# A change to a kernel

A Trainium2 kernel in Tile for eight cores. Each change is traced through the code before it is run; then its result is given, and at the end why.

## The inputs

From the reference program:

~~~python
kernel_name = 'mk_metaformer_d1_conv_nchw128_r4_de9199'
_drawn_inputs = setup_float32
def setup_float32(seed: int=0):
    np.random.seed(seed)
    _w = jnp.asarray
    def _rec_inputs():
        import jax
        import jax.numpy as jnp
        _gk = jax.random.key(0)
        x = -7.109e-05 + 0.9999 * jax.random.normal(jax.random.fold_in(_gk, 1), (8, 32, 64, 64), jnp.float32)
        return x
    x = _rec_inputs()
    def _L0_conv_setup():
        import jax, jax.numpy as jnp
        import numpy as np
        HEADS = 4
        DIM_HEAD = 32
        LN_EPS = 1e-05
        key = jax.random.key(0)
        k1, k2, k3 = jax.random.split(key, 3)
        B, C, T, F = (8, 32, 64, 64)
        hidden = HEADS * DIM_HEAD
        x = jax.random.normal(k1, (B, C, T, F), dtype=jnp.float32)
        w_qkv = jax.random.normal(k2, (hidden * 3, C), dtype=jnp.float32) * (1.0 / np.sqrt(C))
        b_qkv = jnp.zeros((hidden * 3,), dtype=jnp.float32)
        w_out = jax.random.normal(k3, (C, hidden), dtype=jnp.float32) * (1.0 / np.sqrt(hidden))
        b_out = jnp.zeros((C,), dtype=jnp.float32)
        g_ln = jnp.ones((C,), dtype=jnp.float32)
        return {'x': x, 'w_qkv': w_qkv, 'b_qkv': b_qkv, 'w_out': w_out, 'b_out': b_out, 'g_ln': g_ln}
    _L0_conv_all = _L0_conv_setup()
    _L0_conv_in = {k: v for k, v in _L0_conv_all.items() if k in ('w_qkv', 'b_qkv', 'w_out', 'b_out', 'g_ln')}
    del _L0_conv_all
    def _L0_ffn_setup():
        import jax, jax.numpy as jnp
        import numpy as np
        B, N, D, C, E, K = (8, 2048, 32, 32, 8, 2)
        key = jax.random.key(0)
        k0, k1, k2 = jax.random.split(key, 3)
        x = jax.random.normal(k0, (B, N, D), dtype=jnp.float32)
        router_w = jax.random.normal(k1, (D, E), dtype=jnp.float32) * 0.05
        router_b = jnp.zeros((E,), dtype=jnp.float32)
        expert_w = jax.random.normal(k2, (E, D, C), dtype=jnp.float32) * (1.0 / np.sqrt(D))
        expert_b = jnp.zeros((E, C), dtype=jnp.float32)
        return {'x': x, 'router_w': router_w, 'router_b': router_b, 'expert_w': expert_w, 'expert_b': expert_b}
    _L0_ffn_all = _L0_ffn_setup()
    _L0_ffn_in = {k: v for k, v in _L0_ffn_all.items() if k in ('router_w', 'router_b', 'expert_w', 'expert_b')}
    del _L0_ffn_all
    return {'x': x, 'L0_conv_w_qkv': _L0_conv_in['w_qkv'], 'L0_conv_b_qkv': _L0_conv_in['b_qkv'], 'L0_conv_w_out': _L0_conv_in['w_out'], 'L0_conv_b_out': _L0_conv_in['b_out'], 'L0_conv_g_ln': _L0_conv_in['g_ln'], 'L0_ffn_router_w': _L0_ffn_in['router_w'], 'L0_ffn_router_b': _L0_ffn_in['router_b'], 'L0_ffn_expert_w': _L0_ffn_in['expert_w'], 'L0_ffn_expert_b': _L0_ffn_in['expert_b']}
def setup_float32(seed=0):
    import zlib
    import numpy as np
    out = dict(_drawn_inputs(seed))
    spreads = {'L0_conv_b_qkv': (0.0, 2.0),
     'L0_conv_b_out': (0.0, 0.1),
     'L0_conv_g_ln': (1.0, 0.2),
     'L0_ffn_router_b': (0.0, 0.1),
     'L0_ffn_expert_b': (0.0, 0.1)}
    factors = {'L0_conv_w_qkv': 8.0, 'L0_conv_w_out': 8.0}
    for name, (base, spread) in spreads.items():
        noise = np.random.default_rng([zlib.crc32(name.encode()), seed]).standard_normal(out[name].shape)
        drawn = base * np.exp(spread * noise) if base else spread * noise
        out[name] = jnp.asarray(drawn.astype(out[name].dtype))
    for name, factor in factors.items():
        out[name] = (out[name] * factor).astype(out[name].dtype)
    return out
def setup_inputs():
    return {k: jnp.asarray(v).astype(jnp.bfloat16) for k, v in setup_float32(0).items()}
~~~

## The kernel

This version passes the check below.

~~~python
import numpy as np
import ml_dtypes
import concourse.bass as bass
from concourse import mybir
from concourse.libnrt import logical_to_physical_core_id, PhysicalAddress
from concourse.replica_groups import get_dma_mask_from_physical
F32 = mybir.dt.float32
F32R = mybir.dt.float32r
BF = mybir.dt.bfloat16
I32 = mybir.dt.int32
ACT = mybir.ActivationFunctionType
ALU = mybir.AluOpType
AX = mybir.AxisListType
ENG = mybir.EngineType
LN_EXP_SET = 6
NORM2_LIMIT = 160.0
def input_shard_spec():
    return {"x": (("core_a", "core_b", "hbm"), None, None, None)}
def kernel(tc, ins, outs):
    nc = tc.nc
    x_d = ins["x"]
    wqkv, bqkv = ins["L0_conv_w_qkv"], ins["L0_conv_b_qkv"]
    wout, bout, gln = ins["L0_conv_w_out"], ins["L0_conv_b_out"], ins["L0_conv_g_ln"]
    rw, rb = ins["L0_ffn_router_w"], ins["L0_ffn_router_b"]
    ew, eb = ins["L0_ffn_expert_w"], ins["L0_ffn_expert_b"]
    out = outs[0]
    p = np.arange(128)
    eye = np.eye(128)
    bdg = (p[:, None] // 32 == p[None, :] // 32).astype(np.float64)
    cen = eye - bdg / 32.0
    gm = (p[:, None] // 32 == np.arange(4)[None, :]).astype(np.float64)
    z = np.zeros((128, 44))
    for i in range(44):
        if i % 16 >= 12:
            z[:, i] = gm[:, i % 16 - 12]
    last = (p % 32 == 31).astype(np.float64)[:, None]
    sel = np.zeros((128, 4, 128))
    for t in range(4):
        for g in range(4):
            sel[32 * g + 4 * t + p // 32, t, p] = 1.0
    coef = np.ones((128, 2, 33))
    coef[:, 0, 32], coef[:, 1, 32] = 6.0 / 38.4, 0.0
    perm = ((p[:, None] % 32) * 4 + p[:, None] // 32 == p[None, :]).astype(np.float64)
    egm = (p[:, None] // 8 == np.arange(4)[None, :]).astype(np.float64)
    consts = np.concatenate([cen, bdg / 32.0, eye, gm, z, last, coef.reshape(128, 66), egm, perm], axis=1)
    NCB = consts.shape[1]
    cb_d = nc.inline_tensor(consts.astype(ml_dtypes.bfloat16), name="cst_b")
    se_d = nc.inline_tensor(sel.reshape(128, 512).astype(ml_dtypes.bfloat16), name="cst_e")
    with tc.sbuf_pool(name="per", bufs=1) as P, tc.sbuf_pool(name="wk", bufs=3) as W, \
            tc.psum_pool(name="pa", bufs=2) as PA, tc.psum_pool(name="pb", bufs=3) as PB, \
            tc.psum_pool(name="pc", bufs=1) as PC:
        nc.scalar.add_instruction(mybir.InstLoadActFuncSet(
            name=nc.get_next_instruction_name(), act_func_set_id=LN_EXP_SET, ins=[], outs=[]))
        wz = P.tile([128, 512], BF, name="wz")
        nc.vector.memset(wz[:], 0.0)
        xv = x_d[:, :, :, :].rearrange("b c (g t) f -> (b g) c (t f)", g=4)
        x = P.tile([128, 1024], BF, name="x")
        cb = P.tile([128, NCB], BF, name="cb")
        nc.sync.dma_start(out=x[:, 0:512], in_=xv[:, :, 0:512])
        nc.scalar.dma_start(out=cb[:], in_=cb_d[:, :])
        wb3 = P.tile([128, 3, 33], BF, name="wb3")
        nc.sync.dma_start(out=x[:, 512:1024], in_=xv[:, :, 512:1024])
        nc.scalar.dma_start(out=wb3[:, :, 0:32], in_=wqkv[:, :].rearrange("(s p) c -> p s c", s=3))
        nc.sync.dma_start(out=wb3[:, :, 32:33], in_=bqkv[:].rearrange("(s p) -> p s", s=3).unsqueeze(2))
        won = P.tile([32, 128], BF, name="won")
        nc.sync.dma_start(out=won[:], in_=wout[:, :])
        sel = P.tile([128, 4, 128], BF, name="sel")
        nc.sync.dma_start(out=sel[:].rearrange("p a b -> p (a b)"), in_=se_d[:, :])
        cenb, bdgb, ident = (cb[:, 128 * i:128 * i + 128] for i in range(3))
        gmb, zb, lastb = cb[:, 384:388], cb[:, 388:432], cb[:, 432:433]
        coef = cb[:, 433:499].rearrange("p (s c) -> p s c", s=2)
        egmb, permb = cb[0:32, 499:503], cb[:, 503:631]
        bog = P.tile([128, 2], BF, name="bog")
        nc.sync.dma_start(out=bog[:, 0:1], in_=bout[:].unsqueeze(0).unsqueeze(2).to_broadcast([4, 32, 1]))
        nc.sync.dma_start(out=bog[:, 1:2], in_=gln[:].unsqueeze(0).unsqueeze(2).to_broadcast([4, 32, 1]))
        rwr = P.tile([128, 8], BF, name="rwr")
        nc.sync.dma_start(out=rwr[:], in_=rw[:, :].unsqueeze(0).to_broadcast([4, 32, 8]))
        rbt = P.tile([128, 8], BF, name="rbt")
        nc.sync.dma_start(out=rbt[:], in_=rb[:].unsqueeze(0).to_broadcast([128, 8]))
        ebr = P.tile([32, 32], BF, name="ebr")
        nc.sync.dma_start(out=ebr[:], in_=eb[:, :].unsqueeze(0).to_broadcast([4, 8, 32]))
        ewr = P.tile([128, 8, 32], BF, name="ewr")
        for g in range(4):
            nc.gpsimd.dma_start(out=ewr[32 * g:32 * g + 32, :, :], in_=ew[:, :, :].rearrange("e d c -> d e c"))
        eps1 = P.tile([128, 1], F32, name="eps1")
        nc.vector.memset(eps1[:], 1e-6)
        eps2 = P.tile([128, 1], F32, name="eps2")
        nc.vector.memset(eps2[:], 1e-5)
        onec = P.tile([128, 1], BF, name="onec")
        nc.vector.memset(onec[:], 1.0)
        xt = P.tile([128, 32, 32], BF, name="xt")
        nc.gpsimd.memset(xt[:, :, 31:32], 1.0)
        order = tc.manual_schedule(engines={ENG.PE, ENG.Activation, ENG.DVE})
        order.__enter__()
        def warm(wd, n):
            for _ in range(n):
                nc.tensor.matmul(wd, wz[:, 0:128], wz[:, 0:wd.shape[-1]], start=True, stop=True)
        wd = PC.tile([128, 512], F32, name="pt")
        warm(wd[:], 5)
        xl = P.tile([128, 1024], BF, name="xl")
        wT = P.tile([128, 2, 128], BF, name="wT")
        wr = P.tile([128, 2, 4, 32], BF, name="wr")
        halves = [slice(0, 512), slice(512, 1024)]
        parts = [slice(0, 256), slice(256, 512), slice(512, 1024)]
        sq = P.tile([128, 1024], BF, name="sq")
        xcs = [PB.tile([128, 512], F32, name="b") for _ in range(3)]
        vas = [PA.tile([128, 512], F32, name="a") for _ in range(2)]
        lns = [P.tile([128, q.stop - q.start], F32, name="ln1%d" % q.start) for q in parts]
        rss = [P.tile([128, q.stop - q.start], F32, name="rs1%d" % q.start) for q in parts]
        def ln_1(i):
            nc.scalar.activation(lns[i][:], vas[i][:, 0:parts[i].stop - parts[i].start], ACT.Ln, bias=eps1[:, 0:1])
        def exp_1(i):
            nc.scalar.activation(rss[i][:], lns[i][:], ACT.Exp, scale=-0.5)
        def mul_1(i):
            nc.vector.tensor_tensor(xl[:, parts[i]], xcs[i][:, 0:parts[i].stop - parts[i].start], rss[i][:], ALU.mult)
        for i in range(2):
            nc.tensor.matmul(xcs[i][:, 0:256], cenb, x[:, parts[i]], start=True, stop=True)
            nc.scalar.activation(sq[:, parts[i]], xcs[i][:, 0:256], ACT.Square)
        nc.tensor.matmul(xcs[2][:], cenb, x[:, parts[2]], start=True, stop=True)
        for i in range(2):
            nc.tensor.matmul(vas[i][:, 0:256], bdgb, sq[:, parts[i]], start=True, stop=True)
        ln_1(0)
        ln_1(1)
        exp_1(0)
        exp_1(1)
        nc.vector.tensor_copy(wr[:], wb3[:, 0:2, 0:32].unsqueeze(2).to_broadcast([128, 2, 4, 32]))
        tp = PC.tile([128, 2, 128], BF, name="pt")
        for i in range(2):
            nc.tensor.transpose(tp[:, i, :], wr[:, i].rearrange("p g c -> p (g c)"), ident)
        xcb = P.tile([128, 512], BF, name="xcb")
        nc.vector.tensor_copy(xcb[:], xcs[2][:])
        nc.vector.tensor_tensor(sq[:, parts[2]], xcb[:], xcb[:], ALU.mult)
        vas.append(PA.tile([128, 512], F32, name="a"))
        nc.tensor.matmul(vas[2][:], bdgb, sq[:, parts[2]], start=True, stop=True)
        ln_1(2)
        mul_1(0)
        nc.vector.tensor_copy(wT[:], tp[:])
        mul_1(1)
        bqf = P.tile([128, 1], F32, name="bqf")
        nc.vector.tensor_copy(bqf[:], wb3[:, 0, 32:33])
        wqT, wkT = wT[:, 0, :], wT[:, 1, :]
        bocg = P.tile([128, 1], F32, name="bocg")
        boc = bocg[:, 0:1]
        glf = P.tile([128, 1], F32, name="glf")
        wvr = P.tile([128, 4, 32], BF, name="wvr")
        gx = P.tile([128, 4, 33], BF, name="gx")
        nc.gpsimd.tensor_copy(gx[:, :, 32:33], lastb.unsqueeze(1).to_broadcast([128, 4, 1]))
        nc.gpsimd.tensor_tensor(wvr[:, :, 0:31], wb3[:, 2, 0:31].unsqueeze(1).to_broadcast([128, 4, 31]),
                                wb3[:, 2, 31:32].unsqueeze(1).to_broadcast([128, 4, 31]), ALU.subtract)
        nc.gpsimd.tensor_copy(wvr[:, :, 31:32], wb3[:, 2, 32:33].unsqueeze(1).to_broadcast([128, 4, 1]))
        nc.gpsimd.tensor_copy(glf[:], bog[:, 1:2])
        rww = P.tile([128, 288], BF, name="rww")
        nc.gpsimd.tensor_tensor(rww[:, 0:32].rearrange("p (g e) -> p g e", g=4), rwr[:].unsqueeze(1).to_broadcast([128, 4, 8]),
                                gmb.unsqueeze(2).to_broadcast([128, 4, 8]), ALU.mult)
        nc.gpsimd.tensor_copy(rww[:, 32:288].rearrange("p (o e) -> p o e", e=8), ewr[:].rearrange("p e o -> p o e"))
        cgr = P.tile([128, 128], F32R, name="cgr")
        nc.gpsimd.tensor_scalar(cgr[:], cenb, glf[:, 0:1], None, ALU.mult)
        gmn = P.tile([128, 4], BF, name="gmn")
        nc.gpsimd.tensor_scalar(gmn[:], gmb, 1.0 / 32.0, None, ALU.mult)
        dgr = P.tile([128, 128], F32R, name="dgr")
        nc.gpsimd.tensor_scalar(dgr[:], permb, glf[:, 0:1], None, ALU.mult)
        ebd = P.tile([32, 32, 4], BF, name="ebd")
        nc.gpsimd.tensor_tensor(ebd[:], ebr[:].unsqueeze(2).to_broadcast([32, 32, 4]),
                                egmb.unsqueeze(1).to_broadcast([32, 32, 4]), ALU.mult)
        cwx = P.tile([128, 288], BF, name="cwx")
        cwl = P.tile([128, 32], BF, name="cwl")
        cwt = P.tile([128, 288], F32R, name="cwt")
        qe = P.tile([128, 4, 1024], BF, name="qe")
        qn = P.tile([128, 4, 1024], BF, name="qn")
        pts = P.tile([128, 128], BF, name="pts")
        wos = P.tile([128, 1], F32, name="wos")
        woc = P.tile([128, 32], F32, name="woc")
        wom = P.tile([128, 4, 32], BF, name="wom")
        rk = P.tile([128, 1], F32, name="rk")
        mo = P.tile([128, 32], BF, name="mo")
        def grp(g):
            return slice(32 * g, 32 * g + 32)
        def q_exp(h, g2):
            s = halves[h]
            qc = PA.tile([128, 2, 512], F32, name="a")
            for i in range(2):
                g = 2 * g2 + i
                nc.tensor.matmul(qc[:, i, :], wqT[grp(g), :], xl[grp(g), s], start=True, stop=True)
            nc.scalar.activation(qe[:, 2 * g2:2 * g2 + 2, s], qc[:], ACT.Exp, bias=bqf[:, 0:1])
        def q_sums(h):
            sp = (PC.tile([128, 128], F32, name="pt") if h else PB.tile([128, 128], F32, name="b"))
            for t in range(4):
                for g in range(4):
                    nc.tensor.matmul(sp[grp(g), :], zb[:, 12 - 4 * t:44 - 4 * t],
                                     qe[:, g, 512 * h + 128 * t:512 * h + 128 * t + 128], start=t == 0, stop=t == 3)
            return sp
        def q_ln(sp):
            lq = W.tile([128, 128], F32, name="lq")
            nc.scalar.activation(lq[:], sp[:], ACT.Ln)
            return lq
        def q_recip(lq):
            rq = W.tile([128, 128], BF, name="rq")
            nc.scalar.activation(rq[:], lq[:], ACT.Exp, scale=-1.0)
            return rq
        def q_spread(g2, rq):
            rp = PA.tile([128, 2, 512], F32, name="a")
            for t in range(4):
                for i in range(2):
                    g = 2 * g2 + i
                    nc.tensor.matmul(rp[:, i, 128 * t:128 * t + 128], sel[grp(g), t, :], rq[grp(g), :], start=True, stop=True)
            return rp
        def q_spread1(g2, rq):
            rp = [PB.tile([128, 512], F32, name="b") for _ in range(2)]
            for t in range(4):
                for i in range(2):
                    g = 2 * g2 + i
                    nc.tensor.matmul(rp[i][:, 128 * t:128 * t + 128], sel[grp(g), t, :], rq[grp(g), :], start=True, stop=True)
            return rp
        def q_norm1(h, g, rp):
            nc.vector.tensor_tensor(qn[:, g, halves[h]], rp[:], qe[:, g, halves[h]], ALU.mult)
        def q_norm(h, g, rp):
            nc.vector.tensor_tensor(qn[:, g, halves[h]], rp[:, g % 2, :], qe[:, g, halves[h]], ALU.mult)
        def k_exp(hh, g2):
            kp = PA.tile([128, 2, 4, 128], F32, name="a")
            for t in range(4):
                b = 128 * (4 * hh + t)
                for i in range(2):
                    g = 2 * g2 + i
                    nc.tensor.matmul(kp[:, i, t, :], xl[grp(g), b:b + 128], wkT[grp(g), :], start=True, stop=True)
            ke = W.tile([128, 2, 4, 128], BF, name="ke")
            nc.scalar.activation(ke[:], kp[:], ACT.Exp)
            return ke
        def k_sums(pt, hh, g2, ke):
            for t in range(4):
                for i in range(2):
                    j = (2 * t + i) % 4
                    first = hh == 0 and g2 == 0 and t < 2
                    end = hh == 1 and g2 == 1 and t >= 2
                    nc.tensor.matmul(pt[grp(j), 0:128], xt[:, 16 * hh + 4 * t + 2 * g2 + i, :], ke[:, i, t, :], start=first, stop=end)
        wsq = P.tile([128, 2, 33], BF, name="wsq")
        wsf = P.tile([128, 2, 33], F32, name="wsf")
        wn2 = P.tile([128, 2], F32, name="wn2")
        bad = P.tile([128, 2], BF, name="bad")
        flag = P.tile([1, 1], I32, name="flag")
        def bound():
            nc.vector.tensor_tensor(wsq[:], wb3[:, 0:2, :], coef, ALU.mult)
            nc.vector.tensor_tensor(wsf[:], wsq[:], wb3[:, 0:2, :], ALU.mult)
            nc.vector.reduce_sum(wn2[:], wsf[:], AX.X)
            nc.vector.tensor_scalar(bad[:], wn2[:], NORM2_LIMIT, None, ALU.is_ge)
            bdp = PB.tile([1, 1], F32, name="b")
            nc.tensor.matmul(bdp[:], onec[:], bad[:, 0:1], start=True, stop=False)
            nc.tensor.matmul(bdp[:], onec[:], bad[:, 1:2], start=False, stop=True)
            nc.vector.tensor_scalar(flag[:], bdp[:], 0.0, None, ALU.is_gt)
        def shifted_attention():
            wbd = P.tile([128, 2, 4, 128], BF, name="wbd")
            for i in range(2):
                nc.vector.tensor_tensor(wbd[:, i], wT[:, i].unsqueeze(1).to_broadcast([128, 4, 128]),
                                        gmb.unsqueeze(2).to_broadcast([128, 4, 128]), ALU.mult)
            wqb, wkb = (wbd[:, i].rearrange("p g m -> p (g m)") for i in range(2))
            ones = P.tile([128, 128], BF, name="ones")
            nc.vector.memset(ones[:], 1.0)
            mk8 = P.tile([128, 8], F32, name="mk8")
            for g in range(4):
                for h in range(2):
                    kc = PB.tile([128, 512], F32, name="b")
                    nc.tensor.matmul(kc[:], wbd[:, 1, g, :], xl[:, halves[h]], start=True, stop=True)
                    nc.vector.reduce_max(mk8[:, 2 * g + h:2 * g + h + 1], kc[:], AX.X)
            mk = P.tile([128, 1], BF, name="mk")
            nc.vector.reduce_max(mk[:], mk8[:], AX.X)
            mkp = PB.tile([1, 128], F32, name="b")
            nc.tensor.matmul(mkp[:], mk[:], ident, start=True, stop=True)
            nmk = P.tile([128, 128], BF, name="nmk")
            nc.vector.memset(nmk[:], 0.0)
            nc.vector.tensor_scalar(nmk[0:1, :], mkp[:], -1.0, None, ALU.mult)
            bqp = PB.tile([1, 128], BF, name="b")
            nc.tensor.transpose(bqp[:], wb3[:, 0, 32:33], ident)
            bqr = P.tile([128, 128], BF, name="bqr")
            nc.vector.memset(bqr[:], 0.0)
            nc.vector.tensor_copy(bqr[0:1, :], bqp[:])
            mq = P.tile([128, 8, 16], BF, name="mq")
            nmq = P.tile([128, 1024], BF, name="nmq")
            nc.vector.memset(nmq[:], 0.0)
            for t in range(8):
                qp = PB.tile([128, 512], F32, name="b")
                nc.tensor.matmul(qp[:], ones[:], bqr[:].unsqueeze(1).to_broadcast([128, 4, 128]), start=True, stop=False)
                nc.tensor.matmul(qp[:], xl[:, 128 * t:128 * t + 128], wqb, start=False, stop=True)
                nc.vector.reduce_max(mq[:, t, :], qp[:].rearrange("p (a d) -> p a d", d=32), AX.X)
            for h in range(2):
                mqp = PB.tile([16, 512], BF, name="b")
                for t in range(4):
                    nc.tensor.transpose(mqp[:, 128 * t:128 * t + 128], mq[:, 4 * h + t, :], ident)
                nc.vector.tensor_scalar(nmq[0:16, halves[h]], mqp[:], -1.0, None, ALU.mult)
            for h in range(2):
                for g in range(4):
                    qc = PB.tile([128, 512], F32, name="b")
                    nc.tensor.matmul(qc[:], sel[:, g, :], nmq[:, halves[h]], start=True, stop=False)
                    nc.tensor.matmul(qc[:], wbd[:, 0, g, :], xl[:, halves[h]], start=False, stop=True)
                    nc.scalar.activation(qe[:, g, halves[h]], qc[:], ACT.Exp, bias=bqf[:, 0:1])
            sp = PB.tile([128, 512], F32, name="b")
            for g in range(4):
                nc.tensor.matmul(sp[grp(g), :], zb[:, 12:44], qe[:, g, halves[0]], start=True, stop=True)
            rf = P.tile([128, 512], F32, name="rf")
            nc.vector.tensor_scalar(rf[:], sp[:], 0.5, None, ALU.max)
            nc.scalar.activation(rf[:], rf[:], ACT.Ln)
            rq = P.tile([128, 512], BF, name="rq5")
            nc.scalar.activation(rq[:], rf[:], ACT.Exp, scale=-1.0)
            for g in range(4):
                rp = PB.tile([128, 512], F32, name="b")
                nc.tensor.matmul(rp[:], sel[grp(g), 0, :], rq[grp(g), :], start=True, stop=True)
                nc.vector.tensor_tensor(qn[:, g, halves[0]], rp[:], qe[:, g, halves[0]], ALU.mult)
            pp = PC.tile([128, 512], F32, name="pt")
            for t in range(8):
                kp = PB.tile([128, 512], F32, name="b")
                nc.tensor.matmul(kp[:], ones[:], nmk[:].unsqueeze(1).to_broadcast([128, 4, 128]), start=True, stop=False)
                nc.tensor.matmul(kp[:], xl[:, 128 * t:128 * t + 128], wkb, start=False, stop=True)
                ke = W.tile([128, 512], BF, name="kes")
                nc.scalar.activation(ke[:], kp[:], ACT.Exp)
                nc.tensor.matmul(pp[:], xt[:, 4 * t:4 * t + 4, :].rearrange("p g c -> p (g c)"), ke[:], start=t == 0, stop=t == 7)
            for j in range(4):
                nc.vector.tensor_copy(pts[grp(j), :], pp[grp(j), 128 * j:128 * j + 128])
        def m_chain():
            mp = PB.tile([128, 33], F32, name="b")
            for h in range(4):
                nc.tensor.matmul(mp[grp(h), :], pts[:, grp(h)], gx[:, h, :], start=True, stop=True)
            nc.vector.reciprocal(rk[:], mp[:, 32:33])
            nc.vector.tensor_scalar(mo[:], mp[:, 0:32], rk[:, 0:1], None, ALU.mult)
        def attention():
            ke00 = k_exp(0, 0)
            ke01 = k_exp(0, 1)
            sp = q_sums(0)
            lq = q_ln(sp)
            rq = q_recip(lq)
            pt = PC.tile([128, 512], F32, name="pt")
            ke10 = k_exp(1, 0)
            k_sums(pt, 0, 0, ke00)
            ke11 = k_exp(1, 1)
            ra, rb = q_spread1(0, rq)
            k_sums(pt, 0, 1, ke01)
            q_norm1(0, 0, ra)
            q_exp(1, 0)
            q_norm1(0, 1, rb)
            ra, rb = q_spread1(1, rq)
            k_sums(pt, 1, 0, ke10)
            q_norm1(0, 2, ra)
            q_exp(1, 1)
            k_sums(pt, 1, 1, ke11)
            nc.vector.tensor_copy(pts[:], pt[:, 0:128])
            q_norm1(0, 3, rb)
            m_chain()
        bound()
        q_exp(0, 0)
        exp_1(2)
        mul_1(2)
        q_exp(0, 1)
        xtp = PC.tile([128, 32, 32], BF, name="pt")
        for t in range(4):
            nc.tensor.transpose(xtp[:, 4 * t:4 * t + 4, :].rearrange("p g c -> p (g c)"), xl[:, 128 * t:128 * t + 128], ident)
        wtp = PB.tile([128, 32], BF, name="b")
        nc.tensor.transpose(wtp[:], won[:], ident[0:32, 0:32])
        cwp = PB.tile([128, 288], F32, name="b")
        nc.tensor.matmul(cwp[:], cenb, rww[:], start=True, stop=True)
        nc.vector.tensor_copy(xt[:, 0:16, 0:31], xtp[:, 0:16, 0:31])
        for t in range(4, 8):
            nc.tensor.transpose(xtp[:, 4 * t:4 * t + 4, :].rearrange("p g c -> p (g c)"), xl[:, 128 * t:128 * t + 128], ident)
        nc.vector.reduce_sum(wos[:], wtp[:], AX.X)
        nc.vector.tensor_scalar(wos[:], wos[:], -1.0 / 32.0, None, ALU.mult)
        nc.vector.tensor_scalar(woc[:], wtp[:], wos[:, 0:1], 32.0 ** -0.5 / 4096.0, ALU.add, ALU.mult)
        nc.vector.tensor_tensor(wom[:], woc[:].unsqueeze(1).to_broadcast([128, 4, 32]),
                                gmb.unsqueeze(2).to_broadcast([128, 4, 32]), ALU.mult)
        gxp = PB.tile([128, 128], F32, name="b")
        nc.tensor.matmul(gxp[:], wvr[:].rearrange("p j c -> p (j c)"), wom[:].rearrange("p h c -> p (h c)"), start=True, stop=True)
        bp = PB.tile([128, 1], F32, name="b")
        nc.tensor.matmul(bp[:], cenb, bog[:, 0:1], start=True, stop=True)
        need = nc.values_load(flag[0:1, 0:1], engines=(ENG.PE, ENG.Activation, ENG.DVE), min_val=0, max_val=1)
        nc.vector.tensor_copy(xt[:, 16:32, 0:31], xtp[:, 16:32, 0:31])
        nc.vector.tensor_copy(gx[:, :, 0:32], gxp[:].rearrange("p (h c) -> p h c", h=4))
        nc.vector.tensor_copy(cwx[:], cwp[:])
        nc.vector.tensor_tensor(cwl[:], cwp[:, 0:32], cwx[:, 0:32], ALU.subtract)
        nc.vector.tensor_scalar(cwt[:], cwp[:], glf[:, 0:1], None, ALU.mult)
        nc.vector.tensor_copy(bocg[:, 0:1], bp[:])
        with tc.If(need, preferred_fallthrough_block=False) as cmp:
            shifted_attention()
            m_chain()
        with cmp.Else():
            attention()
        tmp = P.tile([128, 1024], F32R, name="tmp")
        gT = P.tile([32, 1024], BF, name="gT")
        ys = P.tile([128, 8, 1024], BF, name="ys")
        zt = P.tile([128, 8, 1024], BF, name="zt")
        G = [128, 4, 4, 8]
        class Half:
            def __init__(self, h, eng):
                self.h, self.s, self.eng = h, halves[h], eng
            def proj(self):
                self.op = PB.tile([128, 512], F32, name="b")
                for g in range(4):
                    nc.tensor.matmul(self.op[grp(g), :], mo[:], qn[:, g, self.s], start=True, stop=True)
            def square2(self):
                self.sq2 = W.tile([128, 512], BF, name="sq2")
                nc.scalar.activation(self.sq2[:], self.op[:], ACT.Square, bias=boc)
            def var2(self):
                self.va = PB.tile([128, 512], F32, name="b")
                nc.tensor.matmul(self.va[:], bdgb, self.sq2[:], start=True, stop=True)
            def ln2(self):
                self.ln = W.tile([128, 512], F32, name="ln512")
                nc.scalar.activation(self.ln[:], self.va[:], ACT.Ln, bias=eps2[:, 0:1])
            def exp2(self):
                self.rs = W.tile([128, 512], F32, name="rs512")
                nc.scalar.activation(self.rs[:], self.ln[:], ACT.Exp, scale=-0.5)
            def norm2(self):
                nc.vector.scalar_tensor_tensor(tmp[:, self.s], self.op[:], boc, self.rs[:], ALU.add, ALU.mult)
            def center(self):
                self.tc = PB.tile([128, 512], F32, name="b")
                nc.tensor.matmul(self.tc[:], cenb, x[:, self.s], start=True, stop=False)
            def center_tmp(self):
                nc.tensor.matmul(self.tc[:], cgr[:], tmp[:, self.s], start=False, stop=True)
            def square3(self):
                self.sq3 = W.tile([128, 512], BF, name="sq3")
                nc.scalar.activation(self.sq3[:], self.tc[:], ACT.Square)
            def logits(self):
                self.lv = PC.tile([128, 4, 36], F32, name="pt")
                for t in range(4):
                    c = slice(512 * self.h + 128 * t, 512 * self.h + 128 * t + 128)
                    nc.tensor.matmul(self.lv[:, t, 0:32], x[:, c], cwx[:, 0:32], start=True, stop=False)
                    nc.tensor.matmul(self.lv[:, t, 0:32], x[:, c], cwl[:], start=False, stop=False)
                    nc.tensor.matmul(self.lv[:, t, 0:32], tmp[:, c], cwt[:, 0:32], start=False, stop=True)
            def var3(self):
                for t in range(4):
                    nc.tensor.matmul(self.lv[:, t, 32:36], self.sq3[:, 128 * t:128 * t + 128], gmn[:], start=True, stop=True)
            def dev3(self):
                l3 = W.tile([128, 4, 4], F32, name="l3")
                nc.scalar.activation(l3[:], self.lv[:, :, 32:36], ACT.Ln, bias=eps2[:, 0:1])
                self.r3 = W.tile([128, 4, 4], F32, name="r3")
                nc.scalar.activation(self.r3[:], l3[:], ACT.Exp, scale=-0.5)
            def experts(self, u):
                y = [PA.tile([128, 2, 2, 256], F32, name="a") for _ in range(2)]
                for k in range(2):
                    for g in range(4):
                        b = 512 * self.h + 128 * (2 * u + k)
                        nc.tensor.matmul(y[g // 2][:, g % 2, k, :], x[grp(g), b:b + 128], cwx[grp(g), 32:288], start=True, stop=False)
                    for g in range(4):
                        b = 512 * self.h + 128 * (2 * u + k)
                        nc.tensor.matmul(y[g // 2][:, g % 2, k, :], tmp[grp(g), b:b + 128], cwt[grp(g), 32:288], start=False, stop=True)
                return y
            def copy(self, u, g2, y):
                k = 4 * self.h + 2 * u
                nc.scalar.copy(ys[:, k:k + 2].rearrange("p t (g c) -> p g t c", g=4)[:, 2 * g2:2 * g2 + 2], y[:])
            def scores(self):
                lr = W.tile(G, F32, name="lr")
                nc.vector.tensor_tensor(lr[:], self.lv[:, :, 0:32].rearrange("p t (g e) -> p t g e", e=8),
                                        self.r3[:].unsqueeze(3).to_broadcast(G), ALU.mult)
                self.lg = W.tile(G, F32, name="lg")
                nc.vector.tensor_tensor(self.lg[:], lr[:], rbt[:].unsqueeze(1).unsqueeze(2).to_broadcast(G), ALU.add)
            def tops(self):
                self.mx = W.tile([128, 4, 4, 8], F32, name="mx")
                for t in range(4):
                    for g in range(4):
                        nc.vector.max(self.mx[:, t, g, :], self.lg[:, t, g, :])
            def shifted(self):
                m1, m2 = self.mx[:, :, :, 0:1], self.mx[:, :, :, 1:2]
                self.dd = W.tile([128, 4, 4, 9], F32, name="dd")
                nc.vector.tensor_tensor(self.dd[:, :, :, 8:9], m2, m1, ALU.subtract)
                nc.vector.tensor_tensor(self.dd[:, :, :, 0:8], self.lg[:], m1.to_broadcast(G), ALU.subtract)
                self.k2 = W.tile(G, F32, name="k2")
                nc.vector.tensor_tensor(self.k2[:], self.lg[:], m2.to_broadcast(G), ALU.is_ge)
            def exps(self):
                self.ex = W.tile([128, 4, 4, 9], F32, name="ex")
                nc.scalar.activation(self.ex[:], self.dd[:], ACT.Exp)
            def gates(self):
                dn = W.tile([128, 4, 4], F32, name="dn")
                nc.vector.tensor_scalar(dn[:], self.ex[:, :, :, 8], 1.0, None, ALU.add)
                em = W.tile(G, F32, name="em")
                self.eng.tensor_tensor(em[:], self.ex[:, :, :, 0:8], self.k2[:], ALU.mult)
                nc.vector.reciprocal(dn[:], dn[:])
                dr = W.tile([128, 4, 4], F32, name="dr")
                nc.vector.tensor_tensor(dr[:], dn[:], self.r3[:], ALU.mult)
                self.gr = W.tile(G, BF, name="gr")
                nc.vector.tensor_tensor(self.gr[:], em[:], dr[:].unsqueeze(3).to_broadcast(G), ALU.mult)
                self.gt = W.tile(G, BF, name="gt")
                self.eng.tensor_tensor(self.gt[:], em[:], dn[:].unsqueeze(3).to_broadcast(G), ALU.mult)
            def times(self, t, eng):
                k = 4 * self.h + t
                eng.tensor_tensor(zt[:, k, :].rearrange("p (o g e) -> p g o e", g=4, e=8),
                                  ys[:, k, :].rearrange("p (g o e) -> p g o e", g=4, e=8),
                                  self.gr[:, t].unsqueeze(2).to_broadcast([128, 4, 32, 8]), ALU.mult)
            def turn_pe(self):
                self.gtp = PC.tile([32, 512], BF, name="pt")
                for t in range(4):
                    nc.tensor.transpose(self.gtp[:, 128 * t:128 * t + 128], self.gt[:, t].rearrange("p g e -> p (g e)"), ident)
            def turn_copy(self):
                nc.scalar.copy(gT[:, self.s], self.gtp[:])
        class Chunk:
            def __init__(self, s):
                self.s, self.w = s, s.stop - s.start
            def residual(self):
                self.fp = PB.tile([128, self.w], F32, name="b")
                nc.tensor.matmul(self.fp[:], permb, x[:, self.s], start=True, stop=False)
                nc.tensor.matmul(self.fp[:], dgr[:], tmp[:, self.s], start=False, stop=False)
            def bias(self, last=False):
                nc.tensor.matmul(self.fp[:], ebd[:].rearrange("p c g -> p (c g)"), gT[:, self.s], start=False, stop=last)
            def add(self, i, last=False):
                k = self.s.start // 128 + i
                for e in range(8):
                    nc.tensor.matmul(self.fp[:, 128 * i:128 * i + 128], zt[:, k, :].rearrange("p (m e) -> p m e", e=8)[:, :, e],
                                     ident, start=False, stop=last and e == 7)
            def finish(self):
                f = own[:, self.s]
                nc.scalar.copy(f, self.fp[:])
                return f
        chunks = [slice(256 * i, 256 * i + 256) for i in range(4)]
        own = P.tile([128, 1024], BF, name="own")
        recv = [P.tile([128, 8, c.stop - c.start], BF, name="recv%d" % c.start) for c in chunks]
        A, B = Half(0, nc.gpsimd), Half(1, nc.vector)
        C = [Chunk(c) for c in chunks]
        wd = PB.tile([128, 256], F32, name="b")
        def idle(n):
            warm(wd[:], n)
        A.proj()
        A.square2()
        sp = q_sums(1)
        idle(3)
        lq = q_ln(sp)
        rq = q_recip(lq)
        A.var2()
        A.ln2()
        A.exp2()
        r0 = q_spread(0, rq)
        A.center()
        r1 = q_spread(1, rq)
        q_norm(1, 0, r0)
        idle(4)
        A.norm2()
        A.center_tmp()
        A.square3()
        A.logits()
        q_norm(1, 1, r0)
        q_norm(1, 2, r1)
        q_norm(1, 3, r1)
        A.var3()
        A.dev3()
        idle(1)
        B.proj()
        A.scores()
        B.square2()
        y0 = A.experts(0)
        A.tops()
        B.var2()
        B.ln2()
        A.copy(0, 0, y0[0])
        B.center()
        A.shifted()
        idle(5)
        A.exps()
        B.exp2()
        A.copy(0, 1, y0[1])
        A.gates()
        B.norm2()
        B.center_tmp()
        B.square3()
        B.logits()
        B.var3()
        B.dev3()
        y1 = A.experts(1)
        A.times(0, nc.vector)
        A.times(1, nc.vector)
        A.copy(1, 0, y1[0])
        A.copy(1, 1, y1[1])
        A.turn_pe()
        A.times(2, nc.gpsimd)
        C[0].residual()
        C[0].add(0)
        B.scores()
        B.tops()
        C[0].add(1)
        y0 = B.experts(0)
        B.shifted()
        B.copy(0, 0, y0[0])
        B.exps()
        A.turn_copy()
        B.copy(0, 1, y0[1])
        A.times(3, nc.vector)
        C[0].bias(True)
        fin = [C[0].finish()]
        y1 = B.experts(1)
        C[1].residual()
        C[1].bias()
        C[1].add(1)
        B.gates()
        B.times(0, nc.vector)
        C[1].add(0, True)
        B.copy(1, 0, y1[0])
        B.times(1, nc.vector)
        B.copy(1, 1, y1[1])
        B.turn_pe()
        fin.append(C[1].finish())
        C[2].residual()
        C[2].add(0)
        B.turn_copy()
        B.times(2, nc.vector)
        C[2].add(1)
        C[2].bias(True)
        B.times(3, nc.vector)
        C[3].residual()
        C[3].bias()
        C[3].add(0)
        fin.append(C[2].finish())
        C[3].add(1, True)
        fin.append(C[3].finish())
        order.__exit__(None, None, None)
        pid = nc.sync.partition_id()
        with tc.collective(replica_groups=[list(range(8))], shared_outs=[r[:] for r in recv], sems=len(chunks)) as cc:
            for arm in tc.SwitchCoreId([ENG.Pool], n=128):
                rank = arm.logical % 8
                base = arm.logical - rank
                me = arm.pa.phys
                if rank:
                    to = logical_to_physical_core_id(base)
                    pa = PhysicalAddress.from_phys(to)
                    for i in range(len(chunks)):
                        cc.remote_dma(recv[i][:, rank, :], fin[i], remote_sem=cc.sems[i], pid=pa.pnc,
                                      routing_id=pa.rid, dma_engine_mask=get_dma_mask_from_physical(me, to))
                else:
                    n = sum(bin(get_dma_mask_from_physical(logical_to_physical_core_id(base + r), me)).count("1")
                            for r in range(1, 8))
                    cc.wait_entry_barrier(synchronizes=[r[:] for r in recv])
                    for i in range(len(chunks)):
                        cc.wait_inc(cc.sems[i], n, acquire=[recv[i][:]])
        ov = out[:, :, :, :].rearrange("b c t f -> b (c t f)").rearrange("b (p j) -> p b j", p=128)
        with tc.If(pid == 0):
            for i, s in enumerate(chunks):
                nc.sync.dma_start(out=ov[:, 1:8, s], in_=recv[i][:, 1:8, :])
                if i % 2:
                    s2 = slice(chunks[i - 1].start, s.stop)
                    nc.sync.dma_start(out=ov[:, 0, s2], in_=own[:, s2])
~~~

## The check

Each version is built for the chip and then run in the instruction-level simulator with its race detector on. The run must end, and the outputs must be finite and agree with the reference within bounds. A version can fail by a data race, a semaphore race, a deadlock, NaN or inf, wrong values, a read of memory that it has not written, or a refusal by the build. The simulator fills memory that was never written with NaN and refuses most reads of bytes that still belong to an earlier tile. Tile gives a tile its slot at its first write; tiles of one tag take their slots in the order in which the code first writes them, while other ready work may be reordered; a deadlock over slots is found when the kernel is built. The race detector takes semaphore waits and drains, with what follows from them, as order. Queue order serves between TensorE's matmuls and transposes, except in the row-tile case below; on another engine it does not order a compute instruction's write after an earlier compute instruction's read, whatever the distance. It also counts as data races, when nothing orders them, two engines on one PSUM bank and 32-partition quadrant, reads included; two matmuls from different row tiles of one tiling mode into one bank and quadrant; and two Pool instructions in which different Q7 cores both read or both write the same 16 partitions, the cores being counted from each operand's start partition. A wait on an engine's compute instruction covers its earlier compute instructions. Most reads of SBUF or PSUM bytes last written under another tensor's name are refused, padding included.

## Change 1, to the kernel above

~~~diff
--- before.py
+++ after.py
@@ -124,17 +124,20 @@
         exp_1(0)
         exp_1(1)
         nc.vector.tensor_copy(wr[:], wb3[:, 0:2, 0:32].unsqueeze(2).to_broadcast([128, 2, 4, 32]))
-        tp = PC.tile([128, 2, 128], BF, name="pt")
+        tp = PC.tile([128, 288], BF, name="pt")
+        wtp = tp[:, 256:288]
         for i in range(2):
-            nc.tensor.transpose(tp[:, i, :], wr[:, i].rearrange("p g c -> p (g c)"), ident)
+            nc.tensor.transpose(tp[:, 128 * i:128 * i + 128], wr[:, i].rearrange("p g c -> p (g c)"), ident)
         xcb = P.tile([128, 512], BF, name="xcb")
         nc.vector.tensor_copy(xcb[:], xcs[2][:])
         nc.vector.tensor_tensor(sq[:, parts[2]], xcb[:], xcb[:], ALU.mult)
         vas.append(PA.tile([128, 512], F32, name="a"))
+        nc.tensor.transpose(wtp, won[:], ident[0:32, 0:32])
         nc.tensor.matmul(vas[2][:], bdgb, sq[:, parts[2]], start=True, stop=True)
         ln_1(2)
+        exp_1(2)
         mul_1(0)
-        nc.vector.tensor_copy(wT[:], tp[:])
+        nc.vector.tensor_copy(wT[:].rearrange("p a b -> p (a b)"), tp[:, 0:256])
         mul_1(1)
         bqf = P.tile([128, 1], F32, name="bqf")
         nc.vector.tensor_copy(bqf[:], wb3[:, 0, 32:33])
@@ -242,6 +245,7 @@
             nc.vector.tensor_tensor(wsf[:], wsq[:], wb3[:, 0:2, :], ALU.mult)
             nc.vector.reduce_sum(wn2[:], wsf[:], AX.X)
             nc.vector.tensor_scalar(bad[:], wn2[:], NORM2_LIMIT, None, ALU.is_ge)
+        def bound_pe():
             bdp = PB.tile([1, 1], F32, name="b")
             nc.tensor.matmul(bdp[:], onec[:], bad[:, 0:1], start=True, stop=False)
             nc.tensor.matmul(bdp[:], onec[:], bad[:, 1:2], start=False, stop=True)
@@ -319,8 +323,21 @@
                 nc.tensor.matmul(mp[grp(h), :], pts[:, grp(h)], gx[:, h, :], start=True, stop=True)
             nc.vector.reciprocal(rk[:], mp[:, 32:33])
             nc.vector.tensor_scalar(mo[:], mp[:, 0:32], rk[:, 0:1], None, ALU.mult)
+        def forms():
+            gxp = PB.tile([128, 128], F32, name="b")
+            nc.tensor.matmul(gxp[:], wvr[:].rearrange("p j c -> p (j c)"), wom[:].rearrange("p h c -> p (h c)"), start=True, stop=True)
+            nc.vector.tensor_copy(gx[:, :, 0:32], gxp[:].rearrange("p (h c) -> p h c", h=4))
+            cwp = PB.tile([128, 288], F32, name="b")
+            nc.tensor.matmul(cwp[:], cenb, rww[:], start=True, stop=True)
+            nc.vector.tensor_copy(cwx[:], cwp[:])
+            nc.vector.tensor_tensor(cwl[:], cwp[:, 0:32], cwx[:, 0:32], ALU.subtract)
+            nc.vector.tensor_scalar(cwt[:], cwp[:], glf[:, 0:1], None, ALU.mult)
+            bp = PB.tile([128, 1], F32, name="b")
+            nc.tensor.matmul(bp[:], cenb, bog[:, 0:1], start=True, stop=True)
+            nc.vector.tensor_copy(bocg[:, 0:1], bp[:])
         def attention():
             ke00 = k_exp(0, 0)
+            forms()
             ke01 = k_exp(0, 1)
             sp = q_sums(0)
             lq = q_ln(sp)
@@ -344,37 +361,25 @@
             m_chain()
         bound()
         q_exp(0, 0)
-        exp_1(2)
+        nc.vector.reduce_sum(wos[:], wtp, AX.X)
+        nc.vector.tensor_scalar(wos[:], wos[:], -1.0 / 32.0, None, ALU.mult)
+        nc.vector.tensor_scalar(woc[:], wtp, wos[:, 0:1], 32.0 ** -0.5 / 4096.0, ALU.add, ALU.mult)
+        nc.vector.tensor_tensor(wom[:], woc[:].unsqueeze(1).to_broadcast([128, 4, 32]),
+                                gmb.unsqueeze(2).to_broadcast([128, 4, 32]), ALU.mult)
+        bound_pe()
         mul_1(2)
         q_exp(0, 1)
         xtp = PC.tile([128, 32, 32], BF, name="pt")
         for t in range(4):
             nc.tensor.transpose(xtp[:, 4 * t:4 * t + 4, :].rearrange("p g c -> p (g c)"), xl[:, 128 * t:128 * t + 128], ident)
-        wtp = PB.tile([128, 32], BF, name="b")
-        nc.tensor.transpose(wtp[:], won[:], ident[0:32, 0:32])
-        cwp = PB.tile([128, 288], F32, name="b")
-        nc.tensor.matmul(cwp[:], cenb, rww[:], start=True, stop=True)
         nc.vector.tensor_copy(xt[:, 0:16, 0:31], xtp[:, 0:16, 0:31])
         for t in range(4, 8):
             nc.tensor.transpose(xtp[:, 4 * t:4 * t + 4, :].rearrange("p g c -> p (g c)"), xl[:, 128 * t:128 * t + 128], ident)
-        nc.vector.reduce_sum(wos[:], wtp[:], AX.X)
-        nc.vector.tensor_scalar(wos[:], wos[:], -1.0 / 32.0, None, ALU.mult)
-        nc.vector.tensor_scalar(woc[:], wtp[:], wos[:, 0:1], 32.0 ** -0.5 / 4096.0, ALU.add, ALU.mult)
-        nc.vector.tensor_tensor(wom[:], woc[:].unsqueeze(1).to_broadcast([128, 4, 32]),
-                                gmb.unsqueeze(2).to_broadcast([128, 4, 32]), ALU.mult)
-        gxp = PB.tile([128, 128], F32, name="b")
-        nc.tensor.matmul(gxp[:], wvr[:].rearrange("p j c -> p (j c)"), wom[:].rearrange("p h c -> p (h c)"), start=True, stop=True)
-        bp = PB.tile([128, 1], F32, name="b")
-        nc.tensor.matmul(bp[:], cenb, bog[:, 0:1], start=True, stop=True)
         need = nc.values_load(flag[0:1, 0:1], engines=(ENG.PE, ENG.Activation, ENG.DVE), min_val=0, max_val=1)
         nc.vector.tensor_copy(xt[:, 16:32, 0:31], xtp[:, 16:32, 0:31])
-        nc.vector.tensor_copy(gx[:, :, 0:32], gxp[:].rearrange("p (h c) -> p h c", h=4))
-        nc.vector.tensor_copy(cwx[:], cwp[:])
-        nc.vector.tensor_tensor(cwl[:], cwp[:, 0:32], cwx[:, 0:32], ALU.subtract)
-        nc.vector.tensor_scalar(cwt[:], cwp[:], glf[:, 0:1], None, ALU.mult)
-        nc.vector.tensor_copy(bocg[:, 0:1], bp[:])
         with tc.If(need, preferred_fallthrough_block=False) as cmp:
             shifted_attention()
+            forms()
             m_chain()
         with cmp.Else():
             attention()
@@ -523,7 +528,7 @@
         A.center()
         r1 = q_spread(1, rq)
         q_norm(1, 0, r0)
-        idle(4)
+        idle(5)
         A.norm2()
         A.center_tmp()
         A.square3()
@@ -531,20 +536,22 @@
         q_norm(1, 1, r0)
         q_norm(1, 2, r1)
         q_norm(1, 3, r1)
+        idle(2)
         A.var3()
         A.dev3()
-        idle(1)
+        idle(2)
         B.proj()
         A.scores()
         B.square2()
         y0 = A.experts(0)
         A.tops()
+        idle(2)
         B.var2()
         B.ln2()
         A.copy(0, 0, y0[0])
         B.center()
         A.shifted()
-        idle(5)
+        idle(9)
         A.exps()
         B.exp2()
         A.copy(0, 1, y0[1])
@@ -566,11 +573,11 @@
         C[0].add(0)
         B.scores()
         B.tops()
+        y0 = B.experts(0)
         C[0].add(1)
-        y0 = B.experts(0)
         B.shifted()
+        B.exps()
         B.copy(0, 0, y0[0])
-        B.exps()
         A.turn_copy()
         B.copy(0, 1, y0[1])
         A.times(3, nc.vector)
~~~

### Trace

1. Diff, in order.
 - `tp` (tag "pt", PC, 1 slot) becomes [128, 288] BF and `wtp` its columns 256:288. The `won` transpose moves ahead of the `vas[2]` matmul.
 - `exp_1(2)` moves up after `ln_1(2)`. The `wT` copy reads `tp[:, 0:256]`.
 - `bound` is split: `bdp` and `flag` go to `bound_pe`.
 - `forms()` collects gxp, cwp and bp (tag "b", PB, 3 slots) and the writes of gx, cwx, cwl, cwt, bocg. It now runs inside both arms of the If.
 - wos, woc and wom are computed before `bound_pe`.
 - Idle counts change: 4 to 5, a new 2, 1 to 2, a new 2, 5 to 9.
 - `C[0].add(1)` goes after `B.experts(0)`; `B.exps` goes before `B.copy(0, 0)`.

2. Size and legality of `tp`. 288 BF are 576 bytes, inside the 2 KiB bank. The two 128-column transposes cover bytes 0-511. `won` [32, 128] becomes [128, 32] at bytes 512-575. Every transpose starts on a 4-byte boundary with an even run, so each two-element word is aligned, which is the case the Trainium skill's PSUM page gives as landing correctly. All 128 partitions of the 288 columns are written under `tp`'s name before any read. `wtp` is already a slice, and its uses drop the `[:]` consistently. VectorE may read BF from PSUM, with a single PSUM input here, so the operands are legal.

3. Does the K=32 transpose of `won` race with the K=128 transposes in one bank? The detector names different row tiles of one tiling mode. The `wr` transposes use the whole 128 rows, so there is only one 32-row tile writing this bank, and nothing in it accumulates. `first_mm` clears status bits only, never the data of columns 0:256. No pair of row tiles exists there.

4. Can VectorE read the `tp` bank while TensorE writes it? The `won` transpose is traced before `nc.vector.tensor_copy(wT[:]...`, and both belong to one tensor. Tile's bank tracking makes the copy wait for all three transposes. After that PE touches vas, qc and bdp, all in other pools. The next write of "pt" is `xtp`, whose slot opens only when wT's copy, `reduce_sum(wos...)` and the `woc` op have finished.

5. Does that longer life of `tp` make a cycle? DVE order: mul_1(0), wT, mul_1(1), bqf, four ops of `bound`, wos, wos, woc, wom, flag, mul_1(2). PE order: vas[2], q_exp(0,0), bdp twice, q_exp(0,1), xtp.
 - wos and woc need only the early transpose.
 - flag needs bdp, which follows q_exp(0,0); that needs wT and xl[0:512], both from mul_1(0), mul_1(1) and the wT copy, all earlier.
 - xtp t=0..3 reads xl[0:512]; t=4..7 needs mul_1(2), which follows flag.
 Every edge points backward in both lists.

6. Slot of `bdp`: xcs hold the three PB slots. xcs[0] and xcs[1] end with mul_1(0) and mul_1(1), before flag on DVE. xcs[2] ends with mul_1(2), after flag, but bdp needs only one free slot and gets xcs[0]'s. That does not block.

7. PA around `exp_1(2)`: vas[0] and vas[1] take the two slots, vas[2] follows ln_1(0), q_exp(0,0) follows ln_1(1), q_exp(0,1) follows ln_1(2). ACT runs ln_1(2), exp_1(2), then the qc exps. lns[2] and rss[2] have their own names, and mul_1(2) waits for rss[2].

8. `forms()` in `attention`. PB: bdp slot 0; gxp, cwp and bp take the three slots, free after mul_1(1), flag and mul_1(2). Then sp of q_sums(0) needs gxp's slot, freed by the gx copy; ra needs cwp's, freed after cwx, cwl, cwt; rb needs bp's, freed by bocg. Those DVE ops wait for gxp, cwp and bp only, issued on PE before k_exp(0,1), and for Pool's glf. q_norm1 is later on DVE. For the second pair, ra and rb take slots freed by lq and q_norm1(0,0). No wait runs ahead to a later PE instruction.

9. Inputs of `forms` before the first read. wvr, rww and glf are Pool writes fed by DMAs, none depending on the branch; wom is on DVE before the If; bog is a DMA. All are traced earlier, so Tile attaches waits. Could a first wait inside an arm be missed on the other path? Both arms call `forms`, and the waits are within each. The arm already held a first use of a DMA'd tile: `sel` in q_spread1 and in shifted_attention. How Tile merges clocks at the join is not printed; the printed use of `mo` and `qn`, both written only in the arms and read after, takes that same route as cwx, cwl, cwt and bocg now do.

10. Removed pre-If work: with gxp gone from before the If, PE's earlier wait on Pool goes too. What depended on it? k_sums reads xt column 31 from Pool's memset, and m_chain reads gx column 32 from Pool; both are recorded dependencies of their own. Nothing relied on a manual wait.

11. Shifted arm: gx is read only in `m_chain`; `forms()` precedes it. shifted_attention reads none of cwx, cwl, cwt, boc. Its PB tiles are consumed before gxp needs a slot. Values match in both arms.

12. Idle matmuls. `wd` (PB) is first written at `idle(3)` and last at `idle(9)`, the position of the former idle(5). Its life spans the same tiles. Meanwhile A.va, A.tc, B.op, B.va and B.tc cycle through the other two slots: A.tc after A.ln2, B.op after A.norm2, B.va after A.square3, B.tc after B.ln2. Each release precedes the need on its engine. wz is set, wd is never read.

13. Tail order. B.experts(0) needs PA slots freed by A.copy(1,0) and A.copy(1,1) on ACT, which precede B.exps. B.exps waits for B.shifted on DVE, which follows B.scores and B.tops, needing lv and r3 only. A.times(3) comes later. C[0].add(1) accumulates into columns 128:256 opened by the full-width residual, and bias(True) still ends the group. PC: gtp waits for B.scores, which follows A.times(1); neither needs PE work after turn_pe. No cycle appears.

14. Weighing: no step leaves a fault. The riskiest new access is the first writing of cwx, cwl, cwt and bocg inside the arms with reads after the join; it is closed by `forms()` standing in both arms and by `mo` taking the same route. Next is the shared `tp` bank, closed by the `xtp` slot wait. The forecast is a pass.

Verdict before the run: it passes the check (chance of passing: 89 in 100).

### Result

The version passed the check.

## Why change 1 passed

A near version deadlocked:

~~~text
concourse.bass_interp.DeadlockException: Deadlock detected!
Tile pt_250 (needed by I-251, InstMatmult from kernel.py::369) is waiting for a slot of tag 'pt' (without tag= or offset=, a tile's tag is its name) of pool 'pc' (bufs=1); all of that tag's slots are held by pt_191.
If the tiles on a line above must be live at the same time, raise bufs= for their tag or give some of them another tag.
Core 0, ins I-252, InstMatmult from kernel.py::369 deadlocked waiting for instruction I-251, InstMatmult from kernel.py::369 to start in instruction I-252
[cut]
~~~

From that version to this one:

~~~diff
--- before.py
+++ after.py
@@ -125,18 +125,18 @@
         exp_1(1)
         nc.vector.tensor_copy(wr[:], wb3[:, 0:2, 0:32].unsqueeze(2).to_broadcast([128, 2, 4, 32]))
-        tp = PC.tile([128, 2, 128], BF, name="pt")
+        tp = PC.tile([128, 288], BF, name="pt")
+        wtp = tp[:, 256:288]
         for i in range(2):
-            nc.tensor.transpose(tp[:, i, :], wr[:, i].rearrange("p g c -> p (g c)"), ident)
+            nc.tensor.transpose(tp[:, 128 * i:128 * i + 128], wr[:, i].rearrange("p g c -> p (g c)"), ident)
         xcb = P.tile([128, 512], BF, name="xcb")
         nc.vector.tensor_copy(xcb[:], xcs[2][:])
         nc.vector.tensor_tensor(sq[:, parts[2]], xcb[:], xcb[:], ALU.mult)
         vas.append(PA.tile([128, 512], F32, name="a"))
+        nc.tensor.transpose(wtp, won[:], ident[0:32, 0:32])
         nc.tensor.matmul(vas[2][:], bdgb, sq[:, parts[2]], start=True, stop=True)
         ln_1(2)
         exp_1(2)
-        wtp = PC.tile([128, 32], BF, name="pt")
-        nc.tensor.transpose(wtp[:], won[:], ident[0:32, 0:32])
         mul_1(0)
-        nc.vector.tensor_copy(wT[:], tp[:])
+        nc.vector.tensor_copy(wT[:].rearrange("p a b -> p (a b)"), tp[:, 0:256])
         mul_1(1)
         bqf = P.tile([128, 1], F32, name="bqf")
@@ -362,4 +362,9 @@
         bound()
         q_exp(0, 0)
+        nc.vector.reduce_sum(wos[:], wtp, AX.X)
+        nc.vector.tensor_scalar(wos[:], wos[:], -1.0 / 32.0, None, ALU.mult)
+        nc.vector.tensor_scalar(woc[:], wtp, wos[:, 0:1], 32.0 ** -0.5 / 4096.0, ALU.add, ALU.mult)
+        nc.vector.tensor_tensor(wom[:], woc[:].unsqueeze(1).to_broadcast([128, 4, 32]),
+                                gmb.unsqueeze(2).to_broadcast([128, 4, 32]), ALU.mult)
         bound_pe()
         mul_1(2)
@@ -371,9 +376,4 @@
         for t in range(4, 8):
             nc.tensor.transpose(xtp[:, 4 * t:4 * t + 4, :].rearrange("p g c -> p (g c)"), xl[:, 128 * t:128 * t + 128], ident)
-        nc.vector.reduce_sum(wos[:], wtp[:], AX.X)
-        nc.vector.tensor_scalar(wos[:], wos[:], -1.0 / 32.0, None, ALU.mult)
-        nc.vector.tensor_scalar(woc[:], wtp[:], wos[:, 0:1], 32.0 ** -0.5 / 4096.0, ALU.add, ALU.mult)
-        nc.vector.tensor_tensor(wom[:], woc[:].unsqueeze(1).to_broadcast([128, 4, 32]),
-                                gmb.unsqueeze(2).to_broadcast([128, 4, 32]), ALU.mult)
         need = nc.values_load(flag[0:1, 0:1], engines=(ENG.PE, ENG.Activation, ENG.DVE), min_val=0, max_val=1)
         nc.vector.tensor_copy(xt[:, 16:32, 0:31], xtp[:, 16:32, 0:31])
~~~

The likeliest place to break was the single slot of tag `pt` in pool `PC` (bufs=1). A new `pt` tile can be written only after every reader of the previous one has finished, and engines in `manual_schedule` keep the written order.

The near version had `wtp = PC.tile([128, 32], BF, name="pt")` but read it on DVE after `nc.vector.tensor_copy(xt[:, 0:16, 0:31], xtp[:, 0:16, 0:31])`. That copy needs the `xtp` transposes, which need the slot, and the slot waits for `reduce_sum(wos[:], wtp[:], AX.X)` and the `woc` op, both behind the copy on DVE. The message fits: `pt_250` waits while `pt_191` holds all slots of `pt`. It prints no variable names, but by the line numbers of the diff's hunks line 369 is the first `xtp` transpose, so `pt_250` is `xtp`; `wtp` is the last `pt` tile written before it, so `pt_191` is `wtp`.

The passing version makes `wtp` columns 256:288 of `tp` (576 bytes, one bank) and places the `wos` and `woc` reads before `bound_pe()`, `mul_1(2)` and the first `xt` copy. Every reader of the tile then precedes any DVE instruction that needs `xtp`. Sharing the tile alone would not have been enough with the late reads (not run).

The rule comes from the code's order and the message. The near build gave no program.

On a chip. No chip run of this version is shown, and a pass in the simulator leaves that open.

The trace in hindsight. The forecast was right; steps 4 and 5 decided it, by letting `xtp` start only after `reduce_sum(wos...)` and `woc`, and by listing both on DVE with no reader of `xtp` before them.

Step 9 is false in "`mo` and `qn`, both written only in the arms": `q_norm(1, 0, r0)` and the three after it write the second half of `qn` after the join. `mo` alone fits the claim.

Step 13 is false in "needing lv and r3 only": `scores` also reads `rbt`.

Step 9 rested on unprinted handling of the join; the pass settles that doubt for the simulator only on the arm that ran, and also the tail order and the `tp` bank.

To carry over. When a change lengthens the life of a tile in a one-slot tag under a manual schedule, check that every reader of the old tile stands, on its engine, before the first instruction that needs the next tile of that tag.
